# A change to a kernel

A Trainium2 kernel in Tile. Each change is traced through the code before it is run; then its result is given, and at the end why.

## The inputs

From the reference program:

~~~python
kernel_name = 'mk_decoder_postln_d1_seqx_r4_360cb6'
~~~

The reference program's inputs, by name, type and shape:

~~~text
x: float32 [16, 256, 512]
ctx_2048: float32 [16, 256, 512]
mask_Bx1x2048_fk1: float32 [16, 1, 512]
L0_attn_W_in_states: float32 [1024, 512]
L0_attn_W_in_gates: float32 [1024, 512]
L0_attn_conv_w: float32 [1024, 4]
L0_attn_conv_b: float32 [1024]
L0_attn_W_dt: float32 [128, 1024]
L0_attn_W_b: float32 [16, 1024]
L0_attn_W_c: float32 [16, 1024]
L0_attn_W_dtproj: float32 [1024, 128]
L0_attn_b_dtproj: float32 [1024]
L0_attn_A_log: float32 [1024, 16]
L0_attn_D: float32 [1024]
L0_attn_W_out: float32 [512, 1024]
L0_xattn_Wq: float32 [256, 256]
L0_xattn_bq: float32 [256]
L0_xattn_Wk: float32 [256, 256]
L0_xattn_bk: float32 [256]
L0_xattn_Wv: float32 [256, 256]
L0_xattn_bv: float32 [256]
L0_ffn_w_gate_up: float32 [4096, 512]
L0_ffn_w_down: float32 [512, 2048]
~~~

## The kernel

This version passes the check below. Parts that the changes do not touch are left out, as marked.

~~~python
import heapq
from contextlib import ExitStack
import concourse.bass as bass
import concourse.tile as tile
from concourse import mybir
from concourse.masks import make_identity
from concourse._compat import with_exitstack
F32 = mybir.dt.float32
F32R = mybir.dt.float32r
BF16 = mybir.dt.bfloat16
FP8 = mybir.dt.float8e4
AF = mybir.ActivationFunctionType
ALU = mybir.AluOpType
AX = mybir.AxisListType
PSUM = bass.MemoryType.PSUM
DRAM = bass.MemoryType.DRAM
P = 128
L = 256
H = 512
DI = 1024
NS = 16
NDT = DI // P
NH = 16
HD = 16
F = 2048
G = 2
NEG = 1000000.0
DSC = 0.25
MAGIC = 12582912.0
LN_EPS = 1e-5
Q_EPS = 1e-5
KROWS = 64
R0 = 2
RM = R0 + 3 * HD
UB = 4
BANKS = {"lg": 1, "mm": 1, "sc": 3}
VW = HD + 1
NB4 = 4
DB = P // NB4
HB = 6
PTB = 2
QKB = 4
WB = 2
DRB = 4
NSL = 32
PREP = -23.0
WSTAT, WQ0, WQ1 = -21.0, 2.0, 2.0
SOFT = -9.3
GATE = (21.4, 23.2, 27.6, 31.4)
OUTP = (25.2, 34.2)
ATT = 41.0
GLEAD = 4.0
WLEAD = (15.0, 7.0)
SLAG = 6
NORM = 82.5
FFN = 91.0
@with_exitstack
def decoder_kernel(ctx, tc, x, xT, ctx_in, mask, winT, wdtT, wbcT, wdpT, woutT, dvec, wqkvT, bqk, bv, wguT, wdnT, out):
    nc = tc.nc
    NB = x.shape[0]
    cp = ctx.enter_context(tc.tile_pool(name="const", bufs=1))
    mp = ctx.enter_context(tc.tile_pool(name="mamba", bufs=1))
    ap_ = ctx.enter_context(tc.tile_pool(name="attn", bufs=1))
    ps = ctx.enter_context(tc.tile_pool(name="ps", bufs=1, space=PSUM))
    dr = ctx.enter_context(tc.tile_pool(name="dram", bufs=1, space=DRAM))
    uid = [0]
    def nm(s):
        uid[0] += 1
        return f"{s}_{uid[0]}"
    def after(later, earlier, sync=False):
        k = mybir.DependencyClass.Sync if sync else mybir.DependencyClass.NoSync
        tc.add_manual_dep(later.ins, earlier.ins.name, mybir.DependencyInfo(k, mybir.DependencyReason.DATA), reason="order")
    def const(shape, dt, s):
        return cp.tile(shape, dt, tag=s, name=s)
    def mt(tag, shape, bufs, dt=F32):
        return mp.tile(shape, dt, tag=tag, name=nm(tag), bufs=bufs)
    def at(tag, shape, bufs, dt=F32):
        return ap_.tile(shape, dt, tag=tag, name=nm(tag), bufs=bufs)
    def qf(shape, dt=F32):
        return ap_.tile(shape, dt, tag="qf", name=nm("qf"), bufs=2)
    heap = []
    now = [0.0]
    def at_time(t, f):
        uid[0] += 1
        heapq.heappush(heap, (t, uid[0], f))
    def defer(dt, f):
        at_time(now[0] + dt, f)
    def wload(src, tag="wr", bufs=3, dt=F32):
        w = mp.tile(list(src.shape), dt, tag=tag, name=nm(tag), bufs=bufs)
        nc.sync.dma_start(out=w, in_=src)
        return w
    def mm_ps(shape, t):
        return ps.tile(shape, F32, tag=t, name=nm(t), bufs=BANKS[t])
    free = {t: [-1e9] * n for t, n in BANKS.items()}
    def chain(t, stages, tag=None, dur=0.0, n=1):
        def go():
            if tag:
                f = free[tag]
                wait = max(f[:n])
                if wait > now[0] + 1e-6:
                    at_time(wait, go)
                    return
                free[tag] = f[n:] + [now[0] + dur] * n
            for dt, fn in stages:
                if dt:
                    defer(dt, fn)
                else:
                    fn()
        at_time(t, go)
    ident = const([P, P], F32, "ident")
    make_identity(nc, ident)
    dv = const([P, NDT, 23], F32, "dv")
    nc.sync.dma_start(out=dv, in_=dvec)
    cw = const([P, NDT, 5], F32, "cw")
    nc.vector.tensor_scalar(cw, dv[:, :, 0:5], 0.5, None, ALU.mult)
    mhalf = const([P, 2], F32, "mhalf")
    nc.vector.memset(mhalf, -0.5)
# ... lines 118 to 121 left out
    sel = const([P, DB], F32, "sel")
    nc.vector.tensor_reduce(sel, ident.rearrange("p (d n) -> p d n", n=NB4), AX.X, ALU.add)
    place = const([P, NB4], F32, "place")
    nc.vector.tensor_reduce(place, ident.rearrange("p (d n) -> p n d", n=NB4), AX.X, ALU.add)
    al = mt("ts", [P, NDT, NS], 1)
    nc.scalar.activation(al, dv[:, :, 7:23], AF.Exp)
    A = const([P, NDT, NB4, NS // NB4], F32, "A")
# ... lines 129 to 131 left out
        p = mm_ps([P, NDT, NB4, NS // NB4], "lg")
# ... lines 133 to 141 left out
    for i in range(2):
        t = ps.tile([P, 2, L], F32, tag=f"dA{i}", name=f"dA{i}", bufs=1)
# ... lines 144 to 146 left out
    av_t = ps.tile([P, 2, L], F32, tag="av", name="av", bufs=1)
# ... lines 148 to 151 left out
    sqk_t = [dr.tile([2, NH, KROWS, H], F32, tag=f"sqk{i}", name=f"sqk{i}") for i in range(2)]
    mrow_q = dr.tile([6, NB, H], F32, tag="mrow_q", name="mrow_q")
    mrow_k = dr.tile([6, NB, H], F32, tag="mrow_k", name="mrow_k")
# ... lines 155 to 157 left out
    def setup_weights():
        nc.sync.dma_start(out=wdt_t, in_=wdtT)
        nc.sync.dma_start(out=wbc_t, in_=wbcT)
# ... lines 161 to 194 left out
    gu_q = dr.tile([4, P, 2, 4 * 512], FP8, tag="gu_q", name="gu_q")
    dn_q = dr.tile([2, P, 2, 4 * 512], FP8, tag="dn_q", name="dn_q")
# ... lines 197 to 199 left out
    def w_load(j):
        c, r = divmod(j, 2)
        src = wguT[:, 2 * r : 2 * r + 2, c * 512 : (c + 1) * 512] if c < 8 else wdnT[:, (c - 8) * 4 + 2 * r : (c - 8) * 4 + 2 * r + 2, :]
        w = at("hq", [P, 2, 512], 4)
        nc.sync.dma_start(out=w, in_=src)
        return w
    def setup_w():
        W = {}
        def load(j):
            W[j] = w_load(j)
        def stat(j):
            nc.vector.tensor_reduce(wst[:, j : j + 1], W.pop(j), AX.XY, ALU.add, apply_absolute_value=True)
        def total():
            s2 = at("ws2", [P, 2], 1)
            nc.vector.tensor_reduce(s2[:, 0:1], wst[:, 0:16], AX.X, ALU.add)
            nc.vector.tensor_reduce(s2[:, 1:2], wst[:, 16:24], AX.X, ALU.add)
            pt = mm_ps([P, 512], "mm")
            ones = at("hq", [P, P], 4)
            nc.vector.memset(ones, 1.0)
            nc.tensor.matmul(pt[:, 0:2], ones, s2, start=True, stop=True)
            nc.vector.tensor_scalar(wsc[:, 0:1], pt[:, 0:1], 1.0 / (2 * F * H), Q_EPS, ALU.mult, ALU.max)
            nc.vector.tensor_scalar(wsc[:, 1:2], pt[:, 1:2], 1.0 / (F * H), Q_EPS, ALU.mult, ALU.max)
            nc.vector.reciprocal(wiv, wsc)
        def clip(j):
            w = W[j]
            k = 0 if j < 16 else 1
            nc.vector.tensor_scalar(w, w, wiv[:, k : k + 1], 1.0, ALU.mult, ALU.min)
            nc.vector.tensor_scalar(w, w, -1.0, MAGIC, ALU.max, ALU.add)
        def quant(j):
            c, r = divmod(j, 2)
            q = mt("fw", [P, 2, 512], 2, FP8)
            nc.scalar.activation(q, W.pop(j), AF.Identity, bias=nmag, saturate=False)
            dst = gu_q[c % 4][:, c // 4] if c < 8 else dn_q[(c - 8) // 2][:, c % 2]
            nc.sync.dma_start(out=dst[:, r * 1024 : (r + 1) * 1024], in_=q.rearrange("p a b -> p (a b)"))
        for j in range(24):
            t = WSTAT + 0.7 * j
            at_time(t - 1.3, lambda j=j: load(j))
            at_time(t, lambda j=j: stat(j))
            t = WQ0 + WQ1 * j
            at_time(t - 1.2, lambda j=j: load(j))
            at_time(t, lambda j=j: clip(j))
            at_time(t + 0.35, lambda j=j: quant(j))
        chain(WSTAT + 0.7 * 24 + 0.2, [(0, total)], "mm", 0.3)
    def layernorm(r, o, t):
        st = at("lst", [P, 2, 6], 2)
        mv = at("lmv", [P, 2, 2], 2)
        rs = at("lrs", [P, 2], 2)
        nb = at("lnb", [P, 2], 2)
        def stats(i):
            nc.vector.bn_stats(st[:, i, :], r[:, i, :])
            nc.vector.bn_aggr(mv[:, i, :], st[:, i, :])
        def small():
            nc.gpsimd.tensor_scalar(rs, mv[:, :, 1], LN_EPS, None, ALU.add)
            nc.gpsimd.tensor_tensor(rs, rs, mhalf, ALU.pow)
            nc.gpsimd.tensor_tensor(nb, mv[:, :, 0], rs, ALU.mult)
            nc.gpsimd.tensor_scalar(nb, nb, -1.0, None, ALU.mult)
        def scale(i):
            nc.scalar.activation(o[:, i, :], r[:, i, :], AF.Identity, bias=nb[:, i : i + 1], scale=rs[:, i : i + 1])
        for i in range(2):
            at_time(t + 0.2 * i, lambda i=i: stats(i))
            at_time(t + 1.0 + 0.2 * i, lambda i=i: scale(i))
        at_time(t + 0.5, small)
    S = [{} for _ in range(NB)]
    def xload(b):
        t = mt("xT", [P, 4, L], 2)
        nc.sync.dma_start(out=t, in_=xT[b].rearrange("(k p) l -> p k l", p=P))
        return t
    win_q, win_t, win_i = [], {}, [0]
    def win_next():
        if win_i[0] < len(win_q):
            _, c0, key = win_q[win_i[0]]
            win_t[key] = wload(winT[:, :, c0 : c0 + 2 * P], "win", WB)
            win_i[0] += 1
    def win_use(ps_t, xt, key):
        project(ps_t, xt, win_t.pop(key))
        defer(0.1, win_next)
    def project(ps_t, xt, ws):
        for i in range(2):
            for k in range(4):
                nc.tensor.matmul(ps_t[:, i, :], ws[:, k, i * P : (i + 1) * P], xt[:, k, :], start=k == 0, stop=k == 3)
    def prep(b):
        st = S[b]
        st["u"] = [None, None]
        T = b * NSL
        def load():
            st["xT"] = xload(b)
        def inproj(d0, t):
            V = {}
            win_q.append((t, d0 * P, (b, d0)))
            def mult():
                V["hs"] = mm_ps([P, 2, L], "lg")
                win_use(V["hs"], st["xT"], (b, d0))
            def first(i):
                if i == 0:
                    V["z"] = mt("tmp", [P, 2, L], 2)
                d = d0 + i
                nc.scalar.activation(V["z"][:, i, :], V["hs"][:, i, :], AF.Identity, bias=cw[:, d, 4:5], scale=cw[:, d, 3:4])
            def conv(i, j):
                z, hs, d, s = V["z"], V["hs"], d0 + i, 3 - j
                nc.vector.scalar_tensor_tensor(
                    z[:, i, s:], hs[:, i, : L - s], cw[:, d, j : j + 1], z[:, i, s:], ALU.mult, ALU.add
                )
            def tanh():
                nc.scalar.activation(V["hs"], V["z"], AF.Tanh)
            def silu():
                if d0 % 4 == 0:
                    st["u"][d0 // 4] = mt("u", [P, 4, L], UB)
                u = st["u"][d0 // 4][:, d0 % 4 : d0 % 4 + 2, :]
                nc.vector.scalar_tensor_tensor(u, V["hs"], 1.0, V["z"], ALU.add, ALU.mult)
            sg = [(0, mult), (1.75, tanh), (2.15, silu)]
            for i in range(2):
                sg.append((0.35 + 0.3 * i, lambda i=i: first(i)))
                for j in (2, 1, 0):
                    sg.append((0.7 + 0.5 * i + 0.15 * (2 - j), lambda i=i, j=j: conv(i, j)))
            chain(t, sg, "lg", 2.3)
        def dt_load():
            st["wdp"] = wload(wdpT, "wr", 1)
        def time_step():
            p = mm_ps([P, 512], "mm")
            for d in range(NDT):
                nc.tensor.matmul(p[:, :L], wdt_t[:, d, :], st["u"][d // 4][:, d % 4, :], start=d == 0, stop=d == NDT - 1)
            def store():
                st["ts"] = mt("ts", [P, L], 1)
                nc.scalar.copy(st["ts"], p[:, :L])
            defer(0.4, store)
        def bc():
            p2 = mm_ps([P, 512], "mm")
            for d in range(NDT):
                nc.tensor.matmul(p2[:32, :L], wbc_t[:, d, :], st["u"][d // 4][:, d % 4, :], start=d == 0, stop=d == NDT - 1)
            def store():
                bc = mt("bc", [32, L], 1)
                nc.scalar.copy(bc, p2[:32, :L])
                st["bcd"] = dr.tile([2 * NS, L], F32, tag="bcd", name=nm("bcd"), bufs=2)
                nc.scalar.dma_start(out=st["bcd"], in_=bc)
            defer(0.4, store)
        def bcast(k, o):
            t = mt(k, [P, NS // NB4, L], 2)
            src = st["bcd"][o : o + NS, :].rearrange("(n j) l -> n (j l)", n=NB4)
            nc.sync.dma_start(out=t, in_=src[None].broadcast_to([DB, NB4, NS // NB4 * L]))
            st[k] = t
        def softplus(hf, t):
            V = {}
            ds = (4 * hf, 4 * hf + 2)
            def mult(d):
                V["p", d] = mm_ps([P, 2, L], "mm")
                for i in range(2):
                    nc.tensor.matmul(V["p", d][:, i, :], st["wdp"][:, (d + i) * P : (d + i + 1) * P], st["ts"], start=True, stop=True)
            def bias(d):
                sp = mt("s", [P, 2, 2, L], 3)
                V["sp", d] = sp
                V["X", d], V["e", d] = sp[:, :, 0, :], sp[:, :, 1, :]
                for i in range(2):
                    nc.scalar.activation(V["X", d][:, i, :], V["p", d][:, i, :], AF.Identity, bias=dv[:, d + i, 6:7])
            def absv(d):
                nc.scalar.activation(V["e", d], V["X", d], AF.Abs)
                nc.scalar.activation(V["e", d], V["e", d], AF.Exp, scale=-1.0)
            def ln():
                V["ln"] = mt("s", [P, 2, 2, L], 3)
                for i, d in enumerate(ds):
                    nc.scalar.activation(V["ln"][:, i], V["e", d], AF.Ln, bias=1.0)
            def one(d):
                V["t"] = mm_ps([P, 2, L], "lg")
                nc.scalar.activation(V["t"], V["e", d], AF.Identity, bias=1.0)
            def rest(d):
                t, X, e = V["t"], V["X", d], V["e", d]
                nc.vector.scalar_tensor_tensor(t, t, 1.0, e, ALU.subtract, ALU.subtract)
                nc.vector.scalar_tensor_tensor(t, X, 0.0, t, ALU.max, ALU.subtract)
            def sums(d):
                t, e = V["t"], V["e", d]
                nc.vector.tensor_tensor(t, t, V["ln"][:, d // 2 % 2], ALU.add)
                nc.vector.tensor_tensor(e, t, st["u"][d // 4][:, d % 4 : d % 4 + 2, :], ALU.mult)
            def store(d):
                nc.scalar.copy(V["X", d], V["t"])
                if d == 0:
                    st["dtd"] = dr.tile([NDT, P, 2, L], F32, tag="dtd", name=nm("dtd"), bufs=3)
                q = st["dtd"][d : d + 2].rearrange("d p k l -> p d (k l)")
                nc.scalar.dma_start(out=q, in_=V["sp", d].rearrange("p d k l -> p d (k l)"))
            def two(d):
                sg = [(0, one), (0.25, rest), (0.6, sums), (0.9, store)]
                chain(now[0], [(dt, lambda f=f: f(d)) for dt, f in sg], "lg", 1.0)
            def lns():
                ln()
                for i, d in enumerate(ds):
                    at_time(now[0] + 0.3 + 1.1 * i, lambda d=d: two(d))
            def one_by_one(i):
                d = ds[i]
                sg = [(0, lambda: mult(d)), (0.45, lambda: bias(d)), (1.0, lambda: absv(d))]
                if i == 0:
                    sg.append((0.6, lambda: one_by_one(1)))
                else:
                    sg.append((1.5, lns))
                chain(now[0], sg, "mm", 0.6)
            at_time(t, lambda: one_by_one(0))
        at_time(T + PREP - 3, load)
        for d in range(0, NDT, 2):
            inproj(d, T + PREP + 3.25 * d / 2)
        t = PREP + 3.25 * 3 + 2.6
        chain(T + t, [(0, time_step)], "mm", 0.5)
        chain(T + t + 0.5, [(0, bc), (1.2, lambda: bcast("B", 0)), (2.0, lambda: bcast("C", NS))], "mm", 0.5)
        at_time(T + t + 0.5, dt_load)
        softplus(0, T + SOFT)
        softplus(1, T + SOFT + 9)
    def scan(b):
        st = S[b]
        H_ = {}
        def fetch(k):
            d, g = divmod(k, NB4)
            t = mt("dtr", [P, 2, L], DRB)
            src = st["dtd"][d, DB * g : DB * g + DB].rearrange("c k l -> c (k l)")
            nc.sync.dma_start(out=t, in_=src.unsqueeze(1).broadcast_to([DB, NB4, 2 * L]))
            st[("dtr", k)] = t
        def first(k):
            H_[k] = mt("h", [P, NS // NB4, L], HB)
            nc.gpsimd.tensor_tensor(H_[k], st["B"], st[("dtr", k)][:, None, 1].broadcast_to([P, NS // NB4, L]), ALU.mult)
        def decay(k, h2):
            d, g = divmod(k, NB4)
            for i in range(2):
                j = 2 * h2 + i
                nc.scalar.activation(dA_t[h2][:, i, 1:], st[("dtr", k)][:, 0, 1:], AF.Exp, scale=A[:, d, g, j : j + 1])
        def run(k, h2):
            seg = H_[k][:, 2 * h2 : 2 * h2 + 2, :].rearrange("p n l -> p (n l)")
            nc.vector.tensor_tensor_scan(seg, dA_t[h2].rearrange("p n l -> p (n l)"), seg, 0.0, ALU.mult, ALU.add)
        def weigh(k):
            st["hC"] = nc.gpsimd.tensor_tensor(H_[k], H_[k], st["C"], ALU.mult)
        def sums(d):
            st["red"] = red = mm_ps([P, 512], "mm")
            for j in range(NS // NB4):
                for g in range(NB4):
                    m = nc.tensor.matmul(
                        red[DB * g : DB * g + DB, :L], sel, H_[4 * d + g][:, j, :], start=j == 0, stop=j == NS // NB4 - 1, tile_position=(0, DB * g)
                    )
                    if j == 0 and g < NB4 - 1:
                        after(m, st["hC"], True)
        def skip(d):
            u = st["u"][d // 4][:, d % 4, :]
            nc.vector.scalar_tensor_tensor(u, u, dv[:, d, 5:6], st["red"][:, :L], ALU.mult, ALU.add)
        for k in range(NSL):
            t = b * NSL + k
            at_time(t - 3.85, lambda k=k: fetch(k))
            at_time(t - 0.75, lambda k=k: first(k))
            for h2 in range(2):
                at_time(t - 0.6 + 0.5 * h2, lambda k=k, h2=h2: decay(k, h2))
                at_time(t + 0.5 * h2, lambda k=k, h2=h2: run(k, h2))
            at_time(t + 0.8, lambda k=k: weigh(k))
            if k % NB4 == NB4 - 1:
                chain(t + 1.25, [(0, lambda k=k: sums(k // NB4)), (0.5, lambda k=k: skip(k // NB4))], "mm", 0.6)
    def attn(b):
        st = S[b]
        sqk = sqk_t[b % 2]
        T = b * NSL
        def load():
            st["ctx"] = wload(ctx_in[b].rearrange("(k p) t -> p k t", p=P), "wr", 1)
            st["ms"] = at("ms", [P, 4], 2)
            nc.sync.dma_start(out=st["ms"], in_=mask[b, 0].rearrange("(k p) -> p k", p=P))
            st["mb"] = at("mb", [P, H], 1)
            nc.sync.dma_start(out=st["mb"], in_=mask[b].broadcast_to([P, H]))
            st["so"] = dr.tile([NH, 2, 32, L], F32, tag="so", name=nm("so"), bufs=2)
            st["sr"] = dr.tile([NH, H], F32, tag="sr", name=nm("sr"), bufs=2)
        def mask_rows():
            for k, src in ((0, mrow_q), (1, mrow_k)):
                nc.sync.dma_start(
                    out=sqk[k, :, RM : RM + 6, :],
                    in_=src[:, b, :][None].broadcast_to([NH, 6, H]),
                )
        def qkproj(m, side, t):
            V = {}
            def mult():
                V["p"] = mm_ps([P, 512], "mm")
                for k in range(2):
                    src = st["x1"] if side == 0 else st["ctx"]
                    nc.tensor.matmul(V["p"], wqkv_t[:, k, 256 * side + m * P : 256 * side + (m + 1) * P], src[:, k, :], start=k == 0, stop=k == 1)
            def bias():
                p = V["p"]
                nc.vector.scalar_tensor_tensor(p, p, bqk_t[:, m, side : side + 1], st["mb"], ALU.add, ALU.mult)
            def hi():
                V["t"] = qf([P, 2, H], F32R)
                nc.scalar.copy(V["t"][:, 0, :], V["p"])
            def lo():
                nc.vector.tensor_tensor(V["t"][:, 1, :], V["p"], V["t"][:, 0, :].bitcast(F32), ALU.subtract)
            def store(s0, n):
                dst = sqk[side, m * 8 : m * 8 + 8, R0:RM, :].rearrange("h (d s) t -> h d s t", s=3)[:, :, s0 : s0 + n, :]
                nc.sync.dma_start(out=dst.rearrange("h d s t -> h d (s t)"), in_=V["t"][:, 0:n, :].rearrange("p s t -> p (s t)").bitcast(F32))
            sg = [(0, mult), (0.3, bias), (0.5, hi), (0.7, lo)]
            for s0, n in ((0, 2), (2, 1)) if side == 0 else ((1, 2), (0, 1)):
                sg.append((1.0, lambda s0=s0, n=n: store(s0, n)))
            chain(t, sg, "mm", 0.85)
        def vproj(s, t):
            V = {}
            def mult():
                V["p"] = mm_ps([P, 256], "mm")
                for k in range(2):
                    nc.tensor.matmul(V["p"], st["ctx"][:, k, s * P : (s + 1) * P], wqkv_t[:, k, 512:768], start=k == 0, stop=k == 1)
            def add():
                nc.vector.tensor_tensor(
                    vaug[:, s, :, 0:HD], V["p"].rearrange("p (h d) -> p h d", h=NH), bv_t.rearrange("p (h d) -> p h d", h=NH), ALU.add
                )
            def scale():
                v = vaug[:, s, :, 0:HD]
                nc.scalar.mul(v, v, st["ms"][:, s : s + 1])
            chain(t, [(0, mult), (0.3, add), (0.55, scale)], "mm", 0.4)
        def gated(d0, t):
            V = {}
            def load():
                st["xTg"] = xload(b)
            def mult():
                V["g"] = mm_ps([P, 2, L], "lg")
                win_use(V["g"], st["xTg"], (b, DI + d0))
            def tanh():
                V["t"] = mt("tmp", [P, 2, L], 2)
                nc.scalar.activation(V["t"], V["g"], AF.Tanh, scale=0.5)
            def silu():
                nc.vector.scalar_tensor_tensor(V["g"], V["t"], 1.0, V["g"], ALU.add, ALU.mult)
            def gate():
                u = st["u"][d0 // 4][:, d0 % 4 : d0 % 4 + 2, :]
                nc.vector.scalar_tensor_tensor(u, u, 0.5, V["g"], ALU.mult, ALU.mult)
            win_q.append((t, DI + d0 * P, (b, DI + d0)))
            if d0 == 0:
                at_time(t - GLEAD, load)
            w = 1.2 if d0 < 6 else 2.5
            chain(t, [(0, mult), (0.65, tanh), (1.0, silu), (w, gate)], "lg", w + 0.15)
        def outproj_load():
            xn = at("xres", [P, 2, H], 3)
            nc.sync.dma_start(out=xn, in_=x[b].rearrange("(k p) h -> p k h", p=P))
            st["x1"] = xn
        def wout_load(hf):
            st[("wout", hf)] = wload(woutT[:, 4 * hf : 4 * hf + 4, :], "wout", 1)
        def outproj(hf, lt, t):
            V = {}
            def mult():
                V["p"] = mm_ps([P, 512], "mm")
                for i in range(4):
                    nc.tensor.matmul(V["p"], st["u"][hf][:, i, lt * P : (lt + 1) * P], st[("wout", hf)][:, i, :], start=i == 0, stop=i == 3)
            def add():
                nc.vector.tensor_tensor(st["x1"][:, lt, :], V["p"], st["x1"][:, lt, :], ALU.add)
            chain(t, [(0, mult), (0.45, add)], "mm", 0.6)
        def fetch(g):
            t = ap_.tile([P, 2, H], F32, tag="qk", name=nm("qk"), bufs=QKB)
            nc.sync.dma_start(out=t, in_=sqk[:, 2 * g : 2 * g + 2].rearrange("s h r t -> (h r) s t"))
            st[("QS", g)] = (t[:, 0, :], t[:, 1, :])
            st[("mx", g)] = at("mx", [P, G, 4], 3)
        def score(lhs, rhs, j, c):
            rows = slice(KROWS * j, KROWS * (j + 1))
            p = mm_ps([P, 512], "sc")
            nc.tensor.matmul(
                p, lhs[rows, c * P : (c + 1) * P].bitcast(F32R), rhs[rows, :].bitcast(F32R), start=True, stop=True
            )
            return p
        def maxima(g, t):
            V = {}
            def split():
                V["d"] = dr.tile([2 * G, 4, P], F32, tag="mxd", name=nm("mxd"), bufs=3)
                mx = st[("mx", g)]
                V["l"] = ml = at("ml", [P, G, 2, 4], 2, F32R)
                nc.gpsimd.tensor_scalar(ml[:, :, 0, :], mx, -1.0, None, ALU.mult)
                nc.gpsimd.tensor_tensor(mx, mx, ml[:, :, 0, :].bitcast(F32), ALU.add)
                nc.gpsimd.tensor_scalar(ml[:, :, 1, :], mx, -1.0, None, ALU.mult)
            def flip():
                V["p"] = mm_ps([P, 512], "mm")
                nc.tensor.transpose(V["p"][: G * 8, :P], V["l"].rearrange("p a b c -> p (a b c)").bitcast(F32), ident)
            def store():
                m = at("mhl", [G * 8, P], 2)
                nc.scalar.copy(m, V["p"][: G * 8, :P])
                nc.scalar.dma_start(out=V["d"].rearrange("r c p -> (r c) p"), in_=m)
            def load():
                nc.sync.dma_start(out=st[("QS", g)][0][KROWS - 2 : KROWS + 2, :], in_=V["d"].rearrange("r c p -> r (c p)"))
            at_time(t, split)
            chain(t + 0.25, [(0, flip), (0.25, store), (0.9, load)], "mm", 0.4)
        def first_pass(g, c, t):
            V = {}
            def mult():
                QS, KS = st[("QS", g)]
                V["p"] = [score(QS, KS, j, c) for j in range(G)]
            def top():
                for j in range(G):
                    nc.vector.tensor_reduce(st[("mx", g)][:, j, c : c + 1], V["p"][j], AX.X, ALU.max)
            chain(t, [(0, mult), (0.22, top)], "sc", 0.4, 2)
        def second_pass(g, c, t):
            V = {}
            def mult():
                QS, KS = st[("QS", g)]
                V["p"] = [score(KS, QS, j, c) for j in range(G)]
            def exp():
                V["e"] = at("pT", [P, G, H], PTB)
                for j in range(G):
                    V["x"] = nc.scalar.activation(V["e"][:, j, :], V["p"][j], AF.Exp, scale=DSC)
            def values():
                av = av_t[:, g % 2, :]
                for j in range(G):
                    for t in range(2):
# ... lines 589 to 598 left out
                        if j < G - 1:
                            after(m, V["x"], True)
            def store():
                o = at("o", [P, L], 2)
                nc.scalar.copy(o, av_t[:, g % 2, :])
                dst = st["so"][G * g : G * g + G].rearrange("h t r l -> (h t r) l")
                nc.scalar.dma_start(out=dst, in_=o)
# ... lines 606 to 609 left out
        def norm_sums():
            mr = at("mr", [P, 64], 2)
            nc.sync.dma_start(out=mr, in_=mask[b, 0].rearrange("(a e) -> a e", a=8)[None].broadcast_to([16, 8, 64]))
            st["mr"] = mr
            st["sm"] = at("sm", [P, 64], 1)
            nc.sync.dma_start(out=st["sm"], in_=st["so"][:, :, HD, :].rearrange("h t (a e) -> (h t) a e", a=4))
            st["no"] = []
            for m in range(2):
                n = qf([P, 2, H])
                for t in range(2):
                    nc.sync.dma_start(out=n[:, 0, t * L : (t + 1) * L], in_=st["so"][8 * m : 8 * m + 8, t, 0:HD, :])
                st["no"].append(n)
        def norm_scale():
            rc = at("rc", [P, 64], 1)
            nc.vector.reciprocal(rc, st["sm"])
            nc.gpsimd.tensor_tensor(rc, rc, st["mr"], ALU.mult)
            defer(0.3, lambda: nc.sync.dma_start(out=st["sr"].rearrange("h (a e) -> (h a) e", a=8), in_=rc))
        def norm_load():
            for m in range(2):
                nc.sync.dma_start(out=st["no"][m][:, 1, :], in_=st["sr"][8 * m : 8 * m + 8, :][:, None, :].broadcast_to([8, HD, H]))
        def norm(m):
            x1 = st["x1"]
            oc, rb = (st["no"][m][:, k, :] for k in range(2))
            nc.gpsimd.tensor_tensor(oc, oc, rb, ALU.mult)
            nc.gpsimd.tensor_tensor(x1[:, m, :], oc, x1[:, m, :], ALU.add)
        def norm_end():
            layernorm(st["x1"], st["x1"], now[0])
            st["x2"] = st["x1"]
        for i in range(4):
            gated(2 * i, T + GATE[i])
        for hf in range(2):
            at_time(T + OUTP[hf] - WLEAD[hf], lambda hf=hf: wout_load(hf))
            for lt in range(2):
                outproj(hf, lt, T + OUTP[hf] + 0.7 * lt)
        at_time(T + OUTP[0] - 3, outproj_load)
        at_time(T + OUTP[1] - 1, load)
        at_time(T + OUTP[1], mask_rows)
        for m in range(2):
            qkproj(m, 1, T + OUTP[1] + 2.4 + 0.7 * m)
            qkproj(m, 0, T + ATT - 3.1 + 0.6 * m)
        at_time(T + OUTP[1] + 1.3, lambda: layernorm(st["x1"], st["x1"], now[0]))
        for g in range(NH // G):
            at_time(T + ATT + 4 * g - 1.0 if g == 0 else T + ATT + 4 * g - 3.6, lambda g=g: fetch(g))
            for c in range(4):
                t = T + ATT + 4 * g + c
                first_pass(g, c, t)
                second_pass(g, c, t + SLAG)
            maxima(g, T + ATT + 4 * g + 4.0)
        for s in range(4):
            vproj(s, T + ATT + SLAG - 1.6 + s)
        for dt, f in (
            (0.9, norm_sums), (1.9, norm_scale), (2.9, norm_load), (4.0, lambda: norm(0)), (4.5, lambda: norm(1)), (5.2, norm_end),
        ):
            at_time(T + NORM + dt, f)
    def ffn(b):
        st = S[b]
        T = b * NSL + FFN
# ... lines 667 to 689 left out
        def flip_in(k):
            p = mm_ps([P, 512], "sc")
            for t in range(2):
                nc.tensor.transpose(p[:, t * P : (t + 1) * P], st["xq"][:, t, k * P : (k + 1) * P], ident)
            defer(0.25, lambda: nc.scalar.activation(st["xqT"][:, k, :], p[:, :L], AF.Identity, bias=nmag))
        def up_load(c):
            st[("wu", c)] = wload(gu_q[c].rearrange("p k (a b) -> p k a b", a=4), "fw", 2, FP8)
        def up(t, c, t0):
            V = {}
            def mult(k):
                V[k] = mm_ps([P, 512], "sc")
                for i in range(4):
                    nc.tensor.matmul(V[k], st["xqT"][:, i, t * P : (t + 1) * P], st[("wu", c)][:, k, i, :], start=i == 0, stop=i == 3)
            def tanh():
                if c == 0 and t == 0:
                    st["hq"] = [[None, None], [None, None]]
                if c % 2 == 0:
                    st["hq"][t][c // 2] = at("hq", [P, 2, 512], 4)
                V["h"] = st["hq"][t][c // 2][:, c % 2, :]
                nc.scalar.activation(V["h"], V[0], AF.Tanh, scale=st["hc"][:, t : t + 1])
            def silu():
                nc.vector.scalar_tensor_tensor(V["h"], V["h"], 1.0, V[0], ALU.add, ALU.mult)
            def prod():
                nc.vector.tensor_tensor(V["h"], V["h"], V[1], ALU.mult)
            chain(t0, [(0, lambda: mult(0)), (0.3, tanh), (0.5, silu)], "sc", 0.65)
            chain(t0 + 0.45, [(0, lambda: mult(1)), (0.4, prod)], "sc", 0.55)
        def quant_h(t, k):
            if k < 2:
                if k == 0:
                    st[("am2", t)] = at("fam2", [P, 2], 2)
                nc.vector.tensor_reduce(st[("am2", t)][:, k : k + 1], st["hq"][t][k], AX.XY, ALU.max, apply_absolute_value=True)
            if k == 2:
                am = at("fam", [P, 1], 1)
                nc.vector.tensor_reduce(am, st[("am2", t)], AX.X, ALU.max)
                c2 = st["c2"][:, t : t + 1]
                nc.vector.tensor_scalar(am, am, c2, Q_EPS, ALU.mult, ALU.max)
                sh = at("fsh", [P, 1], 2)
                nc.vector.reciprocal(sh, am)
                nc.vector.tensor_scalar(sh, sh, c2, 127.0, ALU.mult, ALU.mult)
                od = at("fod", [P, 1], 2)
                nc.vector.tensor_scalar(od, am, wsc[:, 1:2], 1.0 / 127.0, ALU.mult, ALU.mult)
                st[("od", t)], st[("sh", t)] = od, sh
            if k > 2:
                hb = st["hq"][t][k - 3]
                nc.scalar.activation(hb, hb, AF.Identity, bias=pmag, scale=st[("sh", t)])
        def flip(t, q):
            if q == 0:
                st[("hT", t)] = mt("s", [P, 16, P], 3, BF16)
            p = mm_ps([P, 512], "sc")
            for i in range(4):
                nc.tensor.transpose(p[:, i * P : (i + 1) * P], st["hq"][t][q // 2][:, q % 2, i * P : (i + 1) * P], ident)
            dst = st[("hT", t)][:, 4 * q : 4 * q + 4, :].rearrange("p a b -> p (a b)")
            defer(0.3, lambda: nc.scalar.activation(dst, p, AF.Identity, bias=nmag))
        def down_load(q):
            st[("wd", q)] = wload(dn_q[q].rearrange("p k (a b) -> p (k a) b", a=4), "fw", 2, FP8)
        def down(t):
            hT = st[("hT", t)]
            p = mm_ps([P, 512], "lg")
            for q in range(4):
                for i in range(4):
                    nc.tensor.matmul(p, hT[:, 4 * q + i, :], st[("wd", q // 2)][:, q % 2 * 4 + i, :], start=q + i == 0, stop=q == 3 and i == 3)
            def add():
                x2 = st["x2"]
                nc.vector.scalar_tensor_tensor(x2[:, t, :], p, st[("od", t)], x2[:, t, :], ALU.mult, ALU.add)
                if t == 1:
                    defer(0.3, fin)
            defer(1.1, add)
        def fin():
            layernorm(st["x2"], st["x2"], now[0])
            defer(1.8, lambda: nc.sync.dma_start(out=out[b].rearrange("(k p) h -> p k h", p=P), in_=st["x2"]))
        for k, dt in enumerate((0, 0.4, 0.8, 1.1)):
            at_time(T + dt, lambda k=k: quant_in(k))
        for k in range(4):
            chain(T + 1.6 + 0.5 * k, [(0, lambda k=k: flip_in(k))], "sc", 0.4)
            at_time(T + 4 + 2.5 * k - (2.0 if k < 2 else 2.4), lambda k=k: up_load(k))
            for t in range(2):
                up(t, k, T + 4 + 2.5 * k + 1.25 * t)
        E = T + 14
        for q in range(2):
            at_time(E + 0.2 * q, lambda q=q: down_load(q))
        for t in range(2):
            for k, dt in enumerate((0, 0.25, 0.5, 0.8, 1.05)):
                at_time(E + 2.2 * t + dt, lambda t=t, k=k: quant_h(t, k))
            for q in range(4):
                chain(E + 1.1 + 2.2 * t + 0.45 * q, [(0, lambda t=t, q=q: flip(t, q))], "sc", 0.45)
        chain(E + 3.3, [(0, lambda: down(0))], "lg", 1.3)
        chain(E + 5.5, [(0, lambda: down(1))], "lg", 1.3)
    at_time(PREP - 1, setup_weights)
    at_time(2.0, setup_mask)
    setup_w()
    for b in range(NB):
        prep(b)
        scan(b)
# ... lines 783 to 785 left out
    for i in range(WB):
        at_time(PREP - 3 + 0.1 * i, win_next)
    with tc.manual_schedule():
        while heap:
            now[0], _, f = heapq.heappop(heap)
            f()
def _layout(v):
    import numpy as np
    def tile_k(w):
        k, m = w.shape
        return np.ascontiguousarray(w.reshape(k // P, P, m).transpose(1, 0, 2))
# ... lines 797 to 820 left out
        ("woutT", tile_k(v["L0_attn_W_out"].T)),
# ... lines 822 to 828 left out
def _build(v):
# ... lines 830 to 833 left out
    for name, a in _layout(v):
        a = np.ascontiguousarray(a)
        arrays[f"in_{name}"] = a
        args.append(nc.dram_tensor(f"in_{name}", a.shape, mybir.dt.from_np(a.dtype), kind="ExternalInput").ap())
    args.append(nc.dram_tensor("out_0", v["x"].shape, F32, kind="ExternalOutput").ap())
# ... lines 839 to 841 left out
def kernel(**inputs):
    import numpy as np
    from concourse.bass_utils import run_bass_kernel_spmd
    v = {k: np.asarray(a) for k, a in inputs.items()}
    nc, arrays = _build(v)
    r = run_bass_kernel_spmd(nc, [arrays], core_ids=[0])
    return r.results[0]["out_0"]
~~~

## The check

Each version is built for the chip and then run in the instruction-level simulator with its race detector on. The run must end, and the outputs must be finite and agree with the reference within bounds. A version can fail by a data race, a semaphore race, a deadlock, NaN or inf, wrong values, a read of memory that it has not written, or a refusal by the build. The simulator fills memory that was never written with NaN and refuses most reads of bytes that still belong to an earlier tile. Tile gives a tile its slot at its first write; tiles of one tag take their slots in the order in which the code first writes them, while other ready work may be reordered; a deadlock over slots is found when the kernel is built.

## Change 1, to the kernel above

~~~diff
--- before.py
+++ after.py
@@ -43,14 +43,15 @@
 WB = 2
 DRB = 4
 NSL = 32
-PREP = -23.0
+PREP = -22.9
+PSP = 2.5
 WSTAT, WQ0, WQ1 = -21.0, 2.0, 2.0
-SOFT = -9.3
-GATE = (21.4, 23.2, 27.6, 31.4)
-OUTP = (25.2, 34.2)
+SOFT = -10.9
+SOFT2 = 0.0
+GATE = (20.9, 25.8, 27.6, 31.2)
+OUTP = (28.1, 34.6)
 ATT = 41.0
 GLEAD = 4.0
-WLEAD = (15.0, 7.0)
 SLAG = 6
 NORM = 82.5
 FFN = 91.0
@@ -265,18 +266,17 @@
         nc.sync.dma_start(out=t, in_=xT[b].rearrange("(k p) l -> p k l", p=P))
         return t
     win_q, win_t, win_i = [], {}, [0]
+    wout_t = {}
     def win_next():
         if win_i[0] < len(win_q):
             _, c0, key = win_q[win_i[0]]
             win_t[key] = wload(winT[:, :, c0 : c0 + 2 * P], "win", WB)
             win_i[0] += 1
-    def win_use(ps_t, xt, key):
-        project(ps_t, xt, win_t.pop(key))
-        defer(0.1, win_next)
-    def project(ps_t, xt, ws):
-        for i in range(2):
-            for k in range(4):
-                nc.tensor.matmul(ps_t[:, i, :], ws[:, k, i * P : (i + 1) * P], xt[:, k, :], start=k == 0, stop=k == 3)
+    def project(ps_t, xt, key, i):
+        for k in range(4):
+            nc.tensor.matmul(ps_t[:, i, :], win_t[key][:, k, i * P : (i + 1) * P], xt[:, k, :], start=k == 0, stop=k == 3)
+        if i == 1:
+            defer(0.1, win_next)
     def prep(b):
         st = S[b]
         st["u"] = [None, None]
@@ -286,9 +286,10 @@
         def inproj(d0, t):
             V = {}
             win_q.append((t, d0 * P, (b, d0)))
-            def mult():
-                V["hs"] = mm_ps([P, 2, L], "lg")
-                win_use(V["hs"], st["xT"], (b, d0))
+            def mult(i):
+                if i == 0:
+                    V["hs"] = mm_ps([P, 2, L], "lg")
+                project(V["hs"], st["xT"], (b, d0), i)
             def first(i):
                 if i == 0:
                     V["z"] = mt("tmp", [P, 2, L], 2)
@@ -306,12 +307,13 @@
                     st["u"][d0 // 4] = mt("u", [P, 4, L], UB)
                 u = st["u"][d0 // 4][:, d0 % 4 : d0 % 4 + 2, :]
                 nc.vector.scalar_tensor_tensor(u, V["hs"], 1.0, V["z"], ALU.add, ALU.mult)
-            sg = [(0, mult), (1.75, tanh), (2.15, silu)]
+            sg = [(2.0, tanh), (2.35, silu)]
             for i in range(2):
-                sg.append((0.35 + 0.3 * i, lambda i=i: first(i)))
+                sg.append((0.5 * i, lambda i=i: mult(i)))
+                sg.append((0.5 + 0.5 * i, lambda i=i: first(i)))
                 for j in (2, 1, 0):
-                    sg.append((0.7 + 0.5 * i + 0.15 * (2 - j), lambda i=i, j=j: conv(i, j)))
-            chain(t, sg, "lg", 2.3)
+                    sg.append((0.8 + 0.5 * i + 0.15 * (2 - j), lambda i=i, j=j: conv(i, j)))
+            chain(t, sorted(sg, key=lambda x: x[0]), "lg", 2.5)
         def dt_load():
             st["wdp"] = wload(wdpT, "wr", 1)
         def time_step():
@@ -392,13 +394,13 @@
             at_time(t, lambda: one_by_one(0))
         at_time(T + PREP - 3, load)
         for d in range(0, NDT, 2):
-            inproj(d, T + PREP + 3.25 * d / 2)
-        t = PREP + 3.25 * 3 + 2.6
+            inproj(d, T + PREP + PSP * d / 2)
+        t = PREP + PSP * 3 + 3.0
         chain(T + t, [(0, time_step)], "mm", 0.5)
-        chain(T + t + 0.5, [(0, bc), (1.2, lambda: bcast("B", 0)), (2.0, lambda: bcast("C", NS))], "mm", 0.5)
+        chain(T + t + 1.0, [(0, bc), (1.2, lambda: bcast("B", 0)), (2.0, lambda: bcast("C", NS))], "mm", 0.5)
         at_time(T + t + 0.5, dt_load)
         softplus(0, T + SOFT)
-        softplus(1, T + SOFT + 9)
+        softplus(1, T + SOFT2)
     def scan(b):
         st = S[b]
         H_ = {}
@@ -421,9 +423,11 @@
             nc.vector.tensor_tensor_scan(seg, dA_t[h2].rearrange("p n l -> p (n l)"), seg, 0.0, ALU.mult, ALU.add)
         def weigh(k):
             st["hC"] = nc.gpsimd.tensor_tensor(H_[k], H_[k], st["C"], ALU.mult)
-        def sums(d):
-            st["red"] = red = mm_ps([P, 512], "mm")
-            for j in range(NS // NB4):
+        def sums(d, j2):
+            if j2 == 0:
+                st["red"] = mm_ps([P, 512], "mm")
+            red = st["red"]
+            for j in (j2, j2 + 1):
                 for g in range(NB4):
                     m = nc.tensor.matmul(
                         red[DB * g : DB * g + DB, :L], sel, H_[4 * d + g][:, j, :], start=j == 0, stop=j == NS // NB4 - 1, tile_position=(0, DB * g)
@@ -442,7 +446,8 @@
                 at_time(t + 0.5 * h2, lambda k=k, h2=h2: run(k, h2))
             at_time(t + 0.8, lambda k=k: weigh(k))
             if k % NB4 == NB4 - 1:
-                chain(t + 1.25, [(0, lambda k=k: sums(k // NB4)), (0.5, lambda k=k: skip(k // NB4))], "mm", 0.6)
+                d = k // NB4
+                chain(t + 1.25, [(0, lambda d=d: sums(d, 0)), (0.4, lambda d=d: sums(d, 2)), (0.75, lambda d=d: skip(d))], "mm", 0.85)
     def attn(b):
         st = S[b]
         sqk = sqk_t[b % 2]
@@ -501,9 +506,10 @@
             V = {}
             def load():
                 st["xTg"] = xload(b)
-            def mult():
-                V["g"] = mm_ps([P, 2, L], "lg")
-                win_use(V["g"], st["xTg"], (b, DI + d0))
+            def mult(i):
+                if i == 0:
+                    V["g"] = mm_ps([P, 2, L], "lg")
+                project(V["g"], st["xTg"], (b, DI + d0), i)
             def tanh():
                 V["t"] = mt("tmp", [P, 2, L], 2)
                 nc.scalar.activation(V["t"], V["g"], AF.Tanh, scale=0.5)
@@ -515,20 +521,22 @@
             win_q.append((t, DI + d0 * P, (b, DI + d0)))
             if d0 == 0:
                 at_time(t - GLEAD, load)
-            w = 1.2 if d0 < 6 else 2.5
-            chain(t, [(0, mult), (0.65, tanh), (1.0, silu), (w, gate)], "lg", w + 0.15)
+            w = 1.6 if d0 < 6 else 2.8
+            chain(t, [(0, lambda: mult(0)), (0.5, lambda: mult(1)), (1.05, tanh), (1.4, silu), (w, gate)], "lg", w + 0.15)
         def outproj_load():
             xn = at("xres", [P, 2, H], 3)
             nc.sync.dma_start(out=xn, in_=x[b].rearrange("(k p) h -> p k h", p=P))
             st["x1"] = xn
         def wout_load(hf):
-            st[("wout", hf)] = wload(woutT[:, 4 * hf : 4 * hf + 4, :], "wout", 1)
+            wout_t[hf] = wload(woutT[:, 4 * hf : 4 * hf + 4, :], "wout", 1)
         def outproj(hf, lt, t):
             V = {}
             def mult():
                 V["p"] = mm_ps([P, 512], "mm")
                 for i in range(4):
-                    nc.tensor.matmul(V["p"], st["u"][hf][:, i, lt * P : (lt + 1) * P], st[("wout", hf)][:, i, :], start=i == 0, stop=i == 3)
+                    nc.tensor.matmul(V["p"], st["u"][hf][:, i, lt * P : (lt + 1) * P], wout_t[hf][:, i, :], start=i == 0, stop=i == 3)
+                if lt == 1 and b + hf < NB:
+                    defer(0.1, lambda: wout_load(1 - hf))
             def add():
                 nc.vector.tensor_tensor(st["x1"][:, lt, :], V["p"], st["x1"][:, lt, :], ALU.add)
             chain(t, [(0, mult), (0.45, add)], "mm", 0.6)
@@ -638,16 +646,17 @@
         for i in range(4):
             gated(2 * i, T + GATE[i])
         for hf in range(2):
-            at_time(T + OUTP[hf] - WLEAD[hf], lambda hf=hf: wout_load(hf))
             for lt in range(2):
-                outproj(hf, lt, T + OUTP[hf] + 0.7 * lt)
+                outproj(hf, lt, T + OUTP[hf] + 1.0 * lt)
+        if b == 0:
+            at_time(5.0, lambda: wout_load(0))
         at_time(T + OUTP[0] - 3, outproj_load)
         at_time(T + OUTP[1] - 1, load)
         at_time(T + OUTP[1], mask_rows)
         for m in range(2):
-            qkproj(m, 1, T + OUTP[1] + 2.4 + 0.7 * m)
-            qkproj(m, 0, T + ATT - 3.1 + 0.6 * m)
-        at_time(T + OUTP[1] + 1.3, lambda: layernorm(st["x1"], st["x1"], now[0]))
+            qkproj(m, 1, T + OUTP[1] + 2.2 + 0.9 * m)
+            qkproj(m, 0, T + ATT - 2.9 + 0.9 * m)
+        at_time(T + OUTP[1] + 1.6, lambda: layernorm(st["x1"], st["x1"], now[0]))
         for g in range(NH // G):
             at_time(T + ATT + 4 * g - 1.0 if g == 0 else T + ATT + 4 * g - 3.6, lambda g=g: fetch(g))
             for c in range(4):
@@ -744,7 +753,7 @@
             st[("wd", q)] = wload(dn_q[q].rearrange("p k (a b) -> p (k a) b", a=4), "fw", 2, FP8)
         def down(t):
             hT = st[("hT", t)]
-            p = mm_ps([P, 512], "lg")
+            p = mm_ps([P, 512], "mm")
             for q in range(4):
                 for i in range(4):
                     nc.tensor.matmul(p, hT[:, 4 * q + i, :], st[("wd", q // 2)][:, q % 2 * 4 + i, :], start=q + i == 0, stop=q == 3 and i == 3)
@@ -753,7 +762,7 @@
                 nc.vector.scalar_tensor_tensor(x2[:, t, :], p, st[("od", t)], x2[:, t, :], ALU.mult, ALU.add)
                 if t == 1:
                     defer(0.3, fin)
-            defer(1.1, add)
+            defer(0.6, add)
         def fin():
             layernorm(st["x2"], st["x2"], now[0])
             defer(1.8, lambda: nc.sync.dma_start(out=out[b].rearrange("(k p) h -> p k h", p=P), in_=st["x2"]))
@@ -772,8 +781,8 @@
                 at_time(E + 2.2 * t + dt, lambda t=t, k=k: quant_h(t, k))
             for q in range(4):
                 chain(E + 1.1 + 2.2 * t + 0.45 * q, [(0, lambda t=t, q=q: flip(t, q))], "sc", 0.45)
-        chain(E + 3.3, [(0, lambda: down(0))], "lg", 1.3)
-        chain(E + 5.5, [(0, lambda: down(1))], "lg", 1.3)
+        chain(E + 3.3, [(0, lambda: down(0))], "mm", 0.75)
+        chain(E + 5.5, [(0, lambda: down(1))], "mm", 0.75)
     at_time(PREP - 1, setup_weights)
     at_time(2.0, setup_mask)
     setup_w()
~~~

### Trace

1. The diff, in order.
 - Constants: PREP -22.9, PSP 2.5, SOFT -10.9, SOFT2 0.0, new GATE and OUTP; WLEAD removed.
 - `project` is issued per half; `win_t` is no longer popped (tag "win", 2 slots).
 - inproj: half-wise `mult(i)`, "lg" held 2.5.
 - time_step, bc and softplus times move ("mm", "ts", "wr", "s").
 - `sums(d, j2)` in two halves, "mm" held 0.85.
 - gated: two mults, w = 1.6 or 2.8 ("lg").
 - `wout_t` is shared by batches (tag "wout", 1 slot) and loaded from outproj.
 - outproj, qkproj and layernorm times move.
 - `down` moves from "lg" to "mm", held 0.75.

2. Facts on order. The heap pops by `(t, uid)`, and code is traced in pop order. Tile derives its dependencies from that order: a reader traced before a writer gets the old bytes. `chain` delays only for banks, so data order rests on the times. A tie goes to the older uid.

3. `win_t[key]` without pop: the dictionary keeps handles and nothing reads an old key. `win_next` fires 0.1 after half 1, so the second half is traced before the slot's next load. The sequence by t (inproj of b+1 at T+9.1 to 16.6, gates of b from T+20.9) keeps the earlier order. Any sorting of `win_q` lies in unprinted lines. No fault shows here.

4. `sums` halves: start is at j=0 and stop at j=3, both on one "mm" tile held 0.85, with skip at 0.75. The j=0 matmul of g=3 has no manual edge, but it reads the H_ that the last weigh wrote, so Tile orders it itself. `down` on "mm": a [P,512] F32 tile is one bank; add at 0.6 precedes the release at 0.75. Both close.

5. "wout", one slot: half 0 is loaded at 5.0. outproj(0, lt=1) defers the load of half 1, and outproj(1, lt=1) the load of half 0 if b+1 < NB. Each load is traced after the last read of the previous half and before the next use. It closes.

6. "wr", one slot: does ctx of batch b (T+33.6) come before the last wdp read of b+1? softplus(1) takes "mm" at 32.0 to 32.6. sums(7), asked at 32.25, was re-pushed for 32.6 with an older uid than the second softplus chain, so it holds 32.6 to 33.45. mult(6) then runs at 33.45, ahead of the flip asked at 33.25. 33.45 is below 33.6, so it holds, with 0.15 to spare.

7. Second half of u: gated(4) waits to 28.25 at most and gates at 29.85. gated(6) runs at 31.2 and gates at 34.0. skip(7) is at 32.6+0.75 = 33.35, before that gate, and outproj(1,0) is at 34.6. The add of outproj(1,1) is at 36.05, before layernorm at 36.2. Right order.

8. First half of u: does gated(2) finish before outproj(0,0) at T+28.1? Uncontended, the gate is at 25.8+1.6 = 27.4. "lg" is contended by `two` of softplus(0) for b+1, so that must be run. For b=0, no earlier attn has flips on "mm":
 - time_step 19.6–20.1; sums(4) 20.25–21.1; bc, asked at 20.6, 21.1–21.6.
 - softplus mult(0) 21.6–22.2; mult(2) 22.2–22.8; lns at 23.7.
 - two(0) 24.0–25.0; two(2) 25.1–26.1.
 - gated(2) starts at 26.1 and gates at 27.7, before 28.1. Batch 0 is right.

9. For b=1 with b+1 < NB, T=32, attn(0) adds flips at 41+4g+4.25; g=2 gives 53.25, that is T+21.25.
 - bc 53.1–53.6. At 53.1 softplus's `one_by_one` pops and pushes a newer go, so bc's re-pushed go runs first. softplus waits for 53.6; the flip, asked at 53.25, queues behind it.
 - mult(0) 53.6–54.2. The deferred `one_by_one(1)` pops at 54.2 but its go is newer than the flip's re-push, so the flip holds 54.2–54.6.
 - mult(2) at 54.6; lns at 56.1; two(0) 56.4–57.4; two(2) 57.5–58.5.
 - gated(2), asked at 57.8, finds "lg" taken and starts at 58.5: mults at 58.5 and 59.0, tanh 59.55, silu 59.9, gate at 58.5+1.6 = 60.1.
 - outproj(0,0) is asked at 32+28.1 = 60.1. "mm" is free: sums(5) ended at 57.1 and the flip of g=3 at 57.65.

10. A nominal tie, so rounding needs checking. With grid u = 2^-47 in 32..64, the double nearest x.1 lies 0.2u above it. The sums release 52.25+0.85 rounds to 53.1+0.2u, and 64-10.9 gives the same, so bc does precede softplus. Then 53.6+0.2u, 54.2+0.4u, 54.6+0.2u, lns 56.1+0.2u. Adding 0.3 gives 56.4-0.2u, and adding 1.1 rounds to exactly 57.5. The release is exactly 58.5, and 58.5+1.6 rounds to 60.1+0.2u. 32+28.1 is also 60.1+0.2u. The tie is exact. outproj's go was pushed when `attn(1)` was built, the gate at 58.5, so outproj has the older uid and is traced first.

11. Consequence. outproj(0, lt=0) of batch 1 runs `nc.tensor.matmul(V["p"], st["u"][hf][:, i, lt * P : (lt + 1) * P], ...)` for i=0..3 while u slices 2 and 3 still hold the skip result, without `scalar_tensor_tensor(u, u, 0.5, V["g"], ...)`. Tile sees a legal read followed by a later write, so no race and no unwritten bytes arise. lt=1, asked at 61.1, reads gated data. Half the rows of that batch take 256 of 1024 channels ungated: finite, and far off.

12. Does NB reach 3? It does: `NB = x.shape[0]`, and the inputs give x as [16, 256, 512], so NB is 16. "xres" with 3 slots only makes sense with at least three batches in flight: xres lives from T+25 to about T+110, nearly three periods of 32. Unprinted ffn lines of batch b-2 do not exist for b=1, so they cannot shift this count; the unprinted second-pass lines are taken to stay off "lg" and "mm".

13. Weighing. Slots, banks and the wout rotation hold. The one fault is the read of ungated u in batch 1, fixed by the trace order and so present on every schedule. The expected outcome is finite but wrong output; the residual doubt is the unprinted bank users.

Verdict before the run: it gives wrong values (chance of passing: 17 in 100).

### Result

The version produced NaN or inf.

~~~text
NonfiniteError: sqk1_155 has 49152 nan elements, 37.5%
~~~

## Trying a fix

The message gives 49152 NaN, 37.5% of 131072, the size of one `fetch` of `sqk`; 96 rows of 512 are two heads' `R0:RM` rows of one side. In batch 1 "mm" runs sums 68.25-69.1, K m=0 to 69.95, flip to 70.35, K m=1 to 71.2, then Q m=0. Its store is at 72.2, `fetch(0)` at 72.0. The 0.85 hold and later `qkproj` times set this off. Moving the fetch keeps the new spacing. A like slip: steps 9 to 11's tie at 60.1. And flips start at 54.2 and 62.15, so `(0.9, load)` falls at 55.1 and 63.05, past the 55 and 63 passed to `second_pass`; where that is queued rests on left-out lines. A repair must put each write before its reader.

~~~diff
--- before.py
+++ after.py
@@ -50,5 +50,5 @@
 SOFT2 = 0.0
 GATE = (20.9, 25.8, 27.6, 31.2)
-OUTP = (28.1, 34.6)
+OUTP = (28.2, 34.6)
 ATT = 41.0
 GLEAD = 4.0
@@ -572,5 +572,5 @@
                 nc.sync.dma_start(out=st[("QS", g)][0][KROWS - 2 : KROWS + 2, :], in_=V["d"].rearrange("r c p -> r (c p)"))
             at_time(t, split)
-            chain(t + 0.25, [(0, flip), (0.25, store), (0.9, load)], "mm", 0.4)
+            chain(t + 0.25, [(0, flip), (0.25, store), (0.5, load)], "mm", 0.4)
         def first_pass(g, c, t):
             V = {}
@@ -659,5 +659,5 @@
         at_time(T + OUTP[1] + 1.6, lambda: layernorm(st["x1"], st["x1"], now[0]))
         for g in range(NH // G):
-            at_time(T + ATT + 4 * g - 1.0 if g == 0 else T + ATT + 4 * g - 3.6, lambda g=g: fetch(g))
+            at_time(T + ATT + 4 * g - 0.6 if g == 0 else T + ATT + 4 * g - 3.6, lambda g=g: fetch(g))
             for c in range(4):
                 t = T + ATT + 4 * g + c
~~~

The Q store at 72.2 now precedes the fetch at 72.4, itself ahead of the first pass at 73. The gate at 60.1 precedes `outproj` at 60.2. The flips then start at 54.2 and 62.25, so their loads at 54.7 and 62.75 beat 55 and 63, still after the store at 0.25. No slot count changes. Risk remains in "mm" or "sc" users on lines left out and in how Tile orders the late `sums` halves against the six "h" slots. Chance of passing: 73 in 100.

The patched version passed the check.

The run confirms that the store-before-fetch order removes the NaN; it was not run on a chip. The try also blamed the later `qkproj` times, but the 0.85 hold alone is enough: with the old times K of m=0 still starts at 69.1 and the store of Q still falls at 72.2, while with the new times and the old hold of 0.6 it stays before the fetch at 72.0. The patch cures that fault. It gives up 0.4 of lead for `fetch(0)` and 0.1 for the first `outproj`. The `OUTP` and flip-load hunks were not tested alone, and where `second_pass` is queued rests on left-out lines. `fetch(0)` still has a fixed time, only 0.2 after the store, so tying it to the store would be firmer.

## Why change 1 failed

The deciding rule is that of step 2: Tile orders a read only behind writes traced earlier, so a producer that the bank queue delays can be passed by a reader with a fixed time.

Before the change thin margins protected these lines. In batch 1 sums held 0.6 and Q of m=0 was asked at 69.9, which put its store at 71.95, 0.05 before the fetch. Batch 0 has no flip there, so even with the change its store lands at 39.8, before 40.0.

A chip is harmed too, since the built program loads Q rows before they are written.

The trace in hindsight. No step compared `fetch(0)` with qkproj's `store`. Step 1 noted "outproj, qkproj and layernorm times move", and step 7 stopped at layernorm: "The add of outproj(1,1) is at 36.05, before layernorm at 36.2. Right order." That qkproj ran when asked was never tested, although its times, the new hold of sums and the fixed fetch time are all printed. Step 13's "The one fault" is therefore false, and the finite output that it expected did not come.

Steps 8 to 11 followed the right method, in which bank contention delays a producer past a fixed consumer, but at a different pair. The tie at 60.1 was not run alone: the NaN neither confirms nor refutes it, and the patched version removes it by moving `outproj` to 60.2. Step 9 also placed a flip at 54.2 to 54.6 without following its `(0.9, load)` to 55.1.

To carry over. When a hand schedule is retimed or a hold on a shared bank changes, queue every user of that bank for the first batch and for a middle one, and compare each write that may be delayed, to DRAM or to a tile, with every reader whose time does not move with it.
